# A change to a kernel

A Trainium2 kernel in raw Bass. Each change is traced through the code before it is run; then its result is given, and at the end why.

## The kernel

This version passes the check below. Parts that the changes do not touch are left out, as marked.

~~~python
from contextlib import ExitStack
import concourse.bass as bass
from concourse import mybir
F32 = mybir.dt.float32
BF16 = mybir.dt.bfloat16
U32 = mybir.dt.uint32
I32 = mybir.dt.int32
ALU = mybir.AluOpType
ACT = mybir.ActivationFunctionType
AX = mybir.AxisListType.X
P = 128
B, SEQ, D = 8, 256, 256
TILES = B * SEQ // P
KC = D // P
# ... lines 15 to 18 left out
MEM, SH, SD_ = 64, 4, 64
SVW = SD_ + 1
HID = 1024
E_ROUTED, E_ALL, EH = 8, 10, 128
FF = 512
SLOTS, E_SLOT_HID = 1024, 1024
# ... lines 25 to 59 left out
STAGES = list(PACKS)
# ... lines 61 to 72 left out
    at, out = 0, {}
# ... lines 74 to 93 left out
class Signals:
    def __init__(self, pool, stage, trips, lanes, **per):
        self.stage, self.trips, self.lanes, self.per = stage, trips, lanes, per
        at = {n: pool.called(stage, n) for n in per}
        self.sems = {n: pool.lanes(at[n], lanes) for n in per}
        self.base = {n: list(pool.raised[at[n]]) for n in per}
        for n, k in per.items():
            for lane in range(lanes):
                pool.raised[at[n]][lane] += trips * k
        self.ends = [pool.raised["done"][lane] for lane in (0, 1)]
    def up(self, name, lane=0):
        return self.sems[name][lane], 1
    def at(self, name, lane, trip, n):
        k = self.per[name]
        assert n <= k, (self.stage, name, n, k)
        return self.sems[name][lane], trip * k + (self.base[name][lane] + n)
class Chain:
    def __init__(self, eng, sig, lane, trip):
        self.eng, self.sig, self.lane, self.trip, self.n = eng, sig, lane, trip, 0
    def link(self, ins):
        self.n += 1
        ins.then_inc(*self.sig.up("dve_step", self.lane))
        self.eng.wait_ge(*self.sig.at("dve_step", self.lane, self.trip, self.n))
    def close(self):
        assert self.n == self.sig.per["dve_step"], (self.sig.stage, self.n)
# ... lines 119 to 123 left out
        self.tensor, self.size, self.at = tensor, size, 0
    def take(self, *shape, dt=None):
        n = 1
        for s in shape:
            n *= s
        words = n if dt is None else (n + 1) // 2
        ap = self.tensor[:, self.at:self.at + words]
        self.at += words
        assert self.at <= self.size, (self.at, self.size)
        if dt is not None:
            ap = ap.bitcast(dt)
        if len(shape) == 2:
            ap = ap.rearrange("p (a b) -> p a b", a=shape[0])
        if len(shape) == 3:
            ap = ap.rearrange("p (a b c) -> p a b c", a=shape[0], b=shape[1])
        return ap
def enter(k, eng, sig):
    for lane in (0, 1):
        if sig.base["done"][lane]:
            eng.wait_ge(sig.sems["done"][lane], sig.base["done"][lane])
    sem, value = k.loaded[sig.stage]
    if value:
        eng.wait_ge(sem, value)
def hold(k, eng, name):
    eng.sem_inc(k.held[name], 1)
def x_of(k, trip, lane, lanes=2):
    return k.x[:, bass.ts(trip * lanes + lane, 2), :]
# ... lines 151 to 154 left out
def w_of(k, stage, name, rows=None):
    at, n = k.pack[stage][name]
    ap = k.slot[stage][:, at:at + n]
    return ap if rows is None else ap.rearrange("p (r n) -> p r n", r=rows)
def row_of(k, stage, name):
    at, n = k.rows[stage][name]
    return k.slot[stage][0:1, at:at + n]
def spread_of(k, stage, name):
    at, n = k.spread[stage][name]
    return k.slot[stage][:, at:at + n]
def col_of(k, name, c=0, parts=P):
    at, _ = k.colpos[name]
    return k.cols[0:parts, at + c:at + c + 1]
# ... lines 168 to 171 left out
    at, n = k.maskpos[name]
# ... lines 173 to 185 left out
        ins = v.bn_stats(st[:, 6 * t:6 * t + 6], src[:, t, :])
# ... lines 187 to 189 left out
        ins = v.bn_aggr(st[:, 12 + 2 * t:14 + 2 * t], st[:, 6 * t:6 * t + 6])
# ... lines 191 to 194 left out
        ins = v.tensor_scalar(dst[:, t, :], src[:, t, :], st[:, 12 + 2 * t:13 + 2 * t], st[:, 18 + t:19 + t],
                              ALU.subtract, ALU.mult)
# ... lines 197 to 208 left out
    ch = Chain(dve, s.rest, 0, 0)
    for t in range(TILES):
        ins = v.bn_aggr(k.norm[:, t, :], k.stats[:, 6 * t:6 * t + 6])
# ... lines 212 to 215 left out
def ln_apply(k, trip, lane, lanes, dst):
    x, tiles = x_of(k, trip, lane, lanes), bass.ts(trip * lanes + lane, 2)
    norm, rstd = k.norm[:, tiles, :], k.rstd[:, tiles]
    for t in (0, 1):
        ins = k.nc.vector.tensor_scalar(dst[:, t, :], x[:, t, :], norm[:, t, 0:1], rstd[:, t:t + 1], ALU.subtract,
                                        ALU.mult)
    return ins
# ... lines 223 to 226 left out
def transpose_z_tensor(k, pe, sig, lane, trip, src, out):
    for c in range(KC):
        for t in (0, 1):
            ins = k.nc.tensor.transpose(out[:, (2 * c + t) * P:(2 * c + t + 1) * P], src[:, t, c * P:(c + 1) * P],
                                        k.ident[:, :])
    return ins
def products(k, out, pairs, row=None, start=True):
    n = len(pairs) + (row is not None)
    for i, (lhsT, rhs) in enumerate(pairs):
        ins = k.nc.tensor.matmul(out, lhsT, rhs, start=start and i == 0, stop=i == n - 1)
    if row is not None:
        ins = k.nc.tensor.matmul(out, k.ones[0:1, 0:out.shape[0]], row, start=False, stop=True)
    return ins
def proj_feature(k, out, w, src, cols, n):
    return products(k, out, [(w[:, c, cols:cols + n], src[:, c, :]) for c in range(KC)])
def proj_token(k, out, src, t, w, row=None, kc=KC):
# ... lines 243 to 255 left out
    buf.qT = c.take(HC, SEQ)
    buf.kT = c.take(HC, SEQ if a.causal else CTX)
    buf.v = c.take(nkb, H * a.vw)
    buf.s = c.take(4, 512)
    buf.probT = c.take(4, 512)
    buf.raw = c.take(HC, P)
    buf.o = c.take(2, H * a.width)
    buf.oT = c.take(H * a.width // P, SEQ)
    buf.m, buf.rec, buf.sums = c.take(H), c.take(H), c.take(H)
    if a.topk:
        buf.left = c.take(4, 512)
        buf.top = c.take(H, 4 * 8)
# ... lines 268 to 291 left out
    s_ps, s_sb, at = half_views(k, lane, a, buf, r, lo)
# ... lines 293 to 311 left out
    s_ps, s_sb, at = half_views(k, lane, a, buf, r, lo)
# ... lines 313 to 321 left out
    k.nc.scalar.activation(s_sb, s_sb, ACT.Exp, scale=a.scale).then_inc(*sig.up(a.p + "prob", lane))
# ... lines 323 to 369 left out
    at, n = chunks[0], len(chunks)
# ... lines 371 to 376 left out
        ins = k.nc.tensor.transpose(bank(k, lane, 1)[:, c * P:(c + 1) * P], buf.raw[:, c, :], k.ident[:, :])
# ... lines 378 to 381 left out
    at, n = 4 * chunks[0], 4 * len(chunks)
    e = a.width
    rec = buf.rec[:, 0:n]
# ... lines 385 to 396 left out
    for lane, r, before, other, turned in attention_units(a):
        buf = bufs[lane]
# ... lines 399 to 411 left out
    for lane, r, before, other, turned in attention_units(a):
# ... lines 413 to 421 left out
    for lane, r, before, other, turned in attention_units(a):
        ch, buf = chains[lane], bufs[lane]
# ... lines 424 to 449 left out
def out_tensor(k, pe, sig, lane, trip, a, buf, w, row, kc=KC):
    pe.wait_ge(*sig.at(a.p + "oT", lane, trip, 1))
    for t in (0, 1):
        ins = proj_token(k, bank(k, lane, 0)[:, t * D:(t + 1) * D], buf.oT, t * P, w, row, kc)
    ins.then_inc(*sig.up("out_ps", lane))
def residual_vector(k, dve, sig, lane, trip, i=0):
# ... lines 456 to 461 left out
    transpose_z_tensor(k, pe, sig, lane, trip, buf.z, bank(k, lane, 0)).then_inc(*sig.up("zT_ps", lane))
# ... lines 463 to 472 left out
def cross_qkv_tensor(k, pe, sig, lane, trip, a, buf, stage, n=""):
# ... lines 474 to 485 left out
        ins = k.nc.scalar.activation(buf.qT[:, c, :], bank(k, lane, c // 2)[:, c % 2 * SEQ:(c % 2 + 1) * SEQ],
                                     ACT.Identity, bias=col_of(k, bq, c))
# ... lines 488 to 504 left out
    for buf in bufs:
        buf.ctxT = c.take(KC, CTX)
# ... lines 507 to 509 left out
    sig = Signals(k.signals, stage, B // 2, 2, z=1, zT_ps=1, zT=1, ctx=1, qkv_ps=1, q=1, kv=1, oT_ps=1, oT=1,
                  out_ps=1, done=1, dve_step=k.steps[stage], **attention_signals(a), **more)
# ... lines 512 to 515 left out
        for lane, buf in enumerate(s.bufs):
            zT_tensor(k, pe, s.sig, lane, trip, buf)
        for lane, buf in enumerate(s.bufs):
# ... lines 519 to 522 left out
        for lane, buf in enumerate(s.bufs):
            oT_tensor(k, pe, s.sig, lane, trip, s.a, buf)
        for lane, buf in enumerate(s.bufs):
# ... lines 526 to 529 left out
        for lane, buf in enumerate(s.bufs):
            zT_scalar(k, act, s.sig, lane, trip, buf)
        for lane, buf in enumerate(s.bufs):
            q_scalar(k, act, s.sig, lane, trip, s.a, buf, s.stage + "_bq")
        attention_scalar(k, act, s.sig, trip, s.a, s.bufs)
        for lane, buf in enumerate(s.bufs):
# ... lines 536 to 541 left out
        for lane, buf in enumerate(s.bufs):
            ln_vector(k, dve, s.sig, lane, trip, buf)
        for lane, buf in enumerate(s.bufs):
            cross_kv_vector(k, dve, s.sig, lane, trip, s.a, buf, s.stage + "_bk")
        attention_vector(k, dve, s.sig, trip, chains, s.a, s.bufs)
        for lane, buf in enumerate(s.bufs):
            residual_vector(k, dve, s.sig, lane, trip)
        for ch in chains:
# ... lines 550 to 553 left out
        for lane, buf in enumerate(s.bufs):
# ... lines 555 to 557 left out
    buf = Bag(
        zT_all=c.take(KC, B * SEQ + MEM), z_all=c.take((TILES + 1) * D), swa_all=c.take((TILES + 1) * D),
        kT_mem=c.take(KC, MEM), v_mem=c.take(SH * SVW), dw1=c.take(KC, HID), dw2=c.take(HID // P, D),
        db1=c.take(HID // P), db2=c.take(D), keep=c.take(1))
    start = c.at
    buf.z, buf.zT, buf.st = c.take(2, D), c.take(KC, SEQ), c.take(22)
    buf.qT, buf.kT, buf.v = c.take(KC, SEQ), c.take(KC, SEQ), c.take(2, SH * SVW)
    buf.s, buf.probT, buf.o, buf.oT, buf.m = c.take(4, SEQ), c.take(2, 512), c.take(D), c.take(KC, P), c.take(8)
    c.at = start
    grad = Bag(zT=c.take(KC, P), z=c.take(D), sg=c.take(HID), a=c.take(HID), g=c.take(HID),
                           aT=c.take(HID // P, P), e=c.take(D), eT=c.take(KC, P))
    c.at = start
    mem = Bag(zT=c.take(KC, SEQ), swa=c.take(2, D), swaT=c.take(KC, SEQ), aT=c.take(HID // P, SEQ),
                          om=c.take(2, D), omT=c.take(KC, SEQ), g1=c.take(2, D), g2=c.take(2, D))
    buf.grad, buf.mem = grad, mem
# ... lines 573 to 577 left out
    first = dict(window)
    for name in ("s_ps", "s_sb", "prob", "probT_ps", "probT_a", "o_ps", "o", "oT_ps", "oT", "out_ps", "swa"):
        first[name] = 1
    for name in ("z", "z_kept", "zT_ps", "zT"):
        del first[name]
    sig = lambda trips, **per: Signals(k.signals, "L0_attn", trips, 1, **per)
    norms = norms_plan(k, "L0_attn")
    return Bag(
        buf=buf, norms=norms, first=Signals(k.signals, "L0_attn", 1, 2, done=1),
        window_mem=sig(1, dve_step=n["window_mem"], **first), window=sig(B, dve_step=n["window"], **window),
        grad_mem=sig(1, dve_step=n["grad_mem"], **gradient), grad=sig(TILES, dve_step=n["grad"], **gradient),
        update=sig(1, dve_step=n["update"], done=1),
# ... lines 590 to 607 left out
def window_tensor(k, pe, sig, buf, trip, mem=False):
    mm, tr = k.nc.tensor.matmul, k.nc.tensor.transpose
# ... lines 610 to 612 left out
        zT = buf.zT_all[:, :, B * SEQ:B * SEQ + MEM]
# ... lines 614 to 1164 left out
def L1_attn_scalar(k, act, s):
    sig = s.sig
    enter(k, act, sig)
    with act.Fori(0, sig.trips) as trip:
# ... lines 1169 to 1177 left out
        for lane, buf in enumerate(s.bufs):
            act.wait_ge(*sig.at("f_ps", lane, trip, 1))
            for c in range(FF // P):
                ins = k.nc.scalar.activation(buf.f[:, c, :],
                                             bank(k, lane, c // 2)[:, c % 2 * SEQ:(c % 2 + 1) * SEQ], ACT.Relu,
                                             bias=col_of(k, "L1_attn_ff1b", c))
# ... lines 1184 to 1214 left out
def two_attentions_plan(k):
    a, b = attention("self"), attention("cross", p="c_")
    c, bufs = lane_buffers(k)
    for buf in bufs:
        attention_buffers(c, a, buf)
        buf.second = Bag(zT=buf.zT, ctxT=c.take(KC, CTX), qT=buf.qT, kT=buf.kT, v=buf.v, s=buf.s,
                                     probT=buf.probT, raw=buf.raw, o=buf.o, oT=buf.oT, m=buf.m,
                         rec=buf.rec, sums=buf.sums)
        buf.ctxT = buf.second.ctxT
    norms = norms_plan(k, "L1_xattn")
    sig = Signals(k.signals, "L1_xattn", B // 2, 2, z=1, zT_ps=1, zT=1, ctx=1, qkv_ps=1, q=1, v_ps=1, kv=1, oT_ps=1,
                  oT=1, hT_ps=1, zT2=1, c_qkv_ps=1, c_q=1, c_kv=1, c_oT_ps=1, c_oT=1, out_ps=1, done=1,
                  dve_step=k.steps["L1_xattn"], **attention_signals(a), **attention_signals(b))
# ... lines 1228 to 1330 left out
def fp8_plan(k):
# ... lines 1332 to 1336 left out
    w = Bag(q=c.take(KC, D, dt=BF16), u=c.take(KC * D), power=c.take(KC * D), near=c.take(KC * D),
                        scale=c.take(1), **{n: c.take(2) for n in ("r", "rh", "rl", "sh", "sl", "e", "part", "r1", "r2")})
    norms = norms_plan(k, "L1_ffn")
    prep = Signals(k.signals, "L1_ffn", 1, 1, dve_step=k.steps["fp8_prep"], done=1)
    sig = Signals(k.signals, "L1_ffn", B // 2, 2, z=1, zT_ps=1, zT=1, q=1, out_ps=1, done=1,
                  dve_step=k.steps["L1_ffn"])
    return Bag(norms=norms, bufs=bufs, w=w, prep=prep, sig=sig)
def L1_ffn_tensor(k, pe, s):
    sig = s.sig
    enter(k, pe, sig)
    with pe.Fori(0, sig.trips) as trip:
        for lane, buf in enumerate(s.bufs):
            zT_tensor(k, pe, sig, lane, trip, buf)
        for lane, buf in enumerate(s.bufs):
# ... lines 1351 to 1353 left out
            ins.then_inc(*sig.up("out_ps", lane))
def L1_ffn_scalar(k, act, s):
    enter(k, act, s.sig)
    with act.Fori(0, s.sig.trips) as trip:
        for lane, buf in enumerate(s.bufs):
            act.wait_ge(*s.sig.at("zT_ps", lane, trip, 1))
            k.nc.scalar.activation(buf.zb.rearrange("p c t -> p (c t)"), bank(k, lane, 0), ACT.Copy)\
                .then_inc(*s.sig.up("zT", lane))
def L1_ffn_vector(k, dve, s):
# ... lines 1363 to 1370 left out
    v.tensor_tensor(w.scale, scalar_of(k, "s_in"), scalar_of(k, "s_k"), ALU.mult).then_inc(*s.prep.up("done"))
    ch.close()
    enter(k, dve, sig)
    with dve.Fori(0, sig.trips) as trip:
# ... lines 1375 to 1383 left out
        for lane, buf in enumerate(s.bufs):
            ch = chains[lane]
            x = x_of(k, trip, lane)
            dve.wait_ge(*sig.at("out_ps", lane, trip, 1))
# ... lines 1388 to 1430 left out
def group_tensor(k, pe, s, lane, trip, buf, g):
    mm, r = k.nc.tensor.matmul, g // 4
# ... lines 1433 to 1447 left out
def group_out_tensor(k, pe, s, lane, trip, buf, g):
    mm, prob = k.nc.tensor.matmul, s.prob[:, g % 2]
# ... lines 1450 to 1462 left out
def L2_attn_tensor(k, pe, s):
# ... lines 1464 to 1466 left out
    with pe.Fori(0, sig.trips) as trip:
        for lane, buf in enumerate(s.bufs):
# ... lines 1469 to 1471 left out
            transpose_z_tensor(k, pe, sig, lane, trip, buf.z, k.ps[:, 3 * lane, :]).then_inc(*sig.up("zT_ps", lane))
        for lane, buf in enumerate(s.bufs):
            pe.wait_ge(*sig.at("zT", lane, trip, 1))
            for i in (0, 1):
                proj_feature(k, k.ps[0:NH1, 3 * lane, i * SEQ:(i + 1) * SEQ], wqkv, buf.zT, i * NH1, NH1)
# ... lines 1477 to 1489 left out
        for lane, buf in enumerate(s.bufs):
# ... lines 1491 to 1493 left out
            for t in (0, 1):
                ins = products(k, k.ps[:, lane, t * D:(t + 1) * D],
                               [(buf.oT[0:NH1, 0, t * P:(t + 1) * P], w_of(k, st, "wout")[0:NH1, :])])
            ins.then_inc(*sig.up("out_ps", lane))
def L2_attn_scalar(k, act, s):
    sig, a = s.sig, k.nc.scalar.activation
    enter(k, act, sig)
    with act.Fori(0, sig.trips) as trip:
        for lane, buf in enumerate(s.bufs):
            act.wait_ge(*sig.at("zT_ps", lane, trip, 1))
            a(buf.zT.rearrange("p c t -> p (c t)"), k.ps[:, 3 * lane, :], ACT.Copy).then_inc(*sig.up("zT", lane))
        for lane, buf in enumerate(s.bufs):
            for g in range(GROUPS):
# ... lines 1507 to 1509 left out
                elif lane == 1:
                    act.wait_ge(*sig.at("pv_ps", 0, trip, GROUPS - 1 + g))
                a(s.prob[:, g % 2], k.ps[:, 3 * (g % 2):3 * (g % 2) + 3, :], ACT.Exp, scale=NH1 ** -0.5)\
# ... lines 1513 to 1520 left out
def L2_attn_vector(k, dve, s):
# ... lines 1522 to 1528 left out
    with dve.Fori(0, sig.trips) as trip:
        chains = [Chain(dve, sig, lane, trip) for lane in (0, 1)]
# ... lines 1531 to 1547 left out
            for pair in range(GROUPS // 2):
                dve.wait_ge(*sig.at("pv_ps", lane, trip, 2 * pair + 2))
                if pair == 0:
                    dve.wait_ge(*s.moved.at("rows", lane, trip, ROWS_DMAS * 16))
                v.tensor_copy(buf.raw[:, 2 * pair:2 * pair + 2, :].rearrange("p g t -> p (g t)"),
                              k.ps[:, 6 + pair % 2, :]).then_inc(*sig.up("raw", lane))
        for lane, buf in enumerate(s.bufs):
            ch = chains[lane]
            out, sums, rec = (buf.oT[0:NH1, i, :] for i in range(3))
            dve.wait_ge(*s.moved.at("heads", lane, trip, 2 * 4 * 16))
            ch.link(v.reciprocal(rec, sums))
            v.tensor_tensor(out, out, rec, ALU.mult).then_inc(*sig.up("oT", lane))
        for lane, buf in enumerate(s.bufs):
            ch = chains[lane]
            x = x_of(k, trip, lane)
            dve.wait_ge(*sig.at("out_ps", lane, trip, 1))
            v.tensor_tensor(x, x, k.ps[:, lane, :].rearrange("p (t d) -> p t d", t=2), ALU.add)\
                .then_inc(*sig.up("done", lane))
            ch.close()
SC = SLOTS // P
SH_HALF = SLOTS // 2
def slots_plan(k):
    c, bufs = lane_buffers(k, 1)
    buf = bufs[0]
# ... lines 1572 to 1585 stand in the diff
    ch.link(v.tensor_tensor(squares, src, src, ALU.mult))
    ch.link(v.tensor_reduce(st[:, 0:n], squares, AX, ALU.add))
    rsqrt(k, ch.link, st[:, n:2 * n], st[:, 0:n], st[:, 2 * n:3 * n])
    ch.link(v.tensor_scalar(st[:, n:2 * n], st[:, n:2 * n], 1e12, None, ALU.min))
# ... lines 1590 to 1597 stand in the diff
        for c in range(KC):
# ... lines 1599 to 1699 stand in the diff
    enter(k, dve, s.prep)
    norms_vector(k, dve, s.norms)
    rms_vector(k, ch, buf.slots, buf.slots, buf.out, buf.norm, SC).then_inc(*s.prep.up("se"))
    dve.wait_ge(*s.prep.at("seT", 0, 0, 1))
# ... lines 1704 to 1744 stand in the diff
        buf.zn = c.take(2, D)
        buf.a, buf.b, buf.c = c.take(KC, SEQ), c.take(KC, SEQ), c.take(KC, SEQ)
        buf.prod, buf.sum = c.take(KC, SEQ), c.take(KC, SEQ)
    ones = c.take(SEQ)
    norms = norms_plan(k, "L3_attn")
    prep = Signals(k.signals, "L3_attn", 1, 1, done=1)
    sig = Signals(k.signals, "L3_attn", B // 2, 2, z=1, zT_ps=1, zT=1, abc_ps=1, abc=1, o=1, out_ps=1, done=1,
                  dve_step=k.steps["L3_attn"])
    return Bag(norms=norms, bufs=bufs, ones=ones, prep=prep, sig=sig)
def L3_attn_tensor(k, pe, s):
    sig = s.sig
    enter(k, pe, sig)
    with pe.Fori(0, sig.trips) as trip:
        for lane, buf in enumerate(s.bufs):
            pe.wait_ge(*sig.at("z", lane, trip, 1))
            transpose_z_tensor(k, pe, sig, lane, trip, buf.zn, bank(k, lane, 3)).then_inc(*sig.up("zT_ps", lane))
        for lane, buf in enumerate(s.bufs):
            pe.wait_ge(*sig.at("zT", lane, trip, 1))
            for i, w in enumerate(("wa", "wb", "wc")):
                for c in range(KC):
                    ins = proj_feature(k, bank(k, lane, i)[:, c * SEQ:(c + 1) * SEQ], w_of(k, "L3_attn", w, KC),
                                       buf.zT, c * P, P)
            ins.then_inc(*sig.up("abc_ps", lane))
        for lane, buf in enumerate(s.bufs):
            pe.wait_ge(*sig.at("o", lane, trip, 1))
            for t in (0, 1):
                for c in range(KC):
                    ins = k.nc.tensor.transpose(bank(k, lane, 3)[:, (2 * t + c) * P:(2 * t + c + 1) * P],
                                                buf.b[:, c, t * P:(t + 1) * P], k.ident[:, :])
            ins.then_inc(*sig.up("out_ps", lane))
def L3_attn_scalar(k, act, s):
    sig, a = s.sig, k.nc.scalar.activation
    enter(k, act, sig)
    with act.Fori(0, sig.trips) as trip:
        for lane, buf in enumerate(s.bufs):
            act.wait_ge(*sig.at("zT_ps", lane, trip, 1))
            for c in range(KC):
                ins = a(buf.zT[:, c, :], bank(k, lane, 3)[:, c * SEQ:(c + 1) * SEQ], ACT.Identity,
                        bias=col_of(k, "L3_attn_be", c), scale=col_of(k, "L3_attn_g", c))
            ins.then_inc(*sig.up("zT", lane))
        for lane, buf in enumerate(s.bufs):
            act.wait_ge(*sig.at("abc_ps", lane, trip, 1))
            for i, (dst, fn, b) in enumerate(((buf.a, ACT.Sigmoid, "ba"), (buf.b, ACT.Identity, "bb"),
                                              (buf.c, ACT.Identity, "bc"))):
                for c in range(KC):
                    ins = a(dst[:, c, :], bank(k, lane, i)[:, c * SEQ:(c + 1) * SEQ], fn,
                            bias=col_of(k, "L3_attn_" + b, c))
            ins.then_inc(*sig.up("abc", lane))
def L3_attn_vector(k, dve, s):
# ... lines 1794 to 1798 left out
    with dve.Fori(0, sig.trips) as trip:
        chains = [Chain(dve, sig, lane, trip) for lane in (0, 1)]
        for lane, buf in enumerate(s.bufs):
            ch = chains[lane]
            dve.wait_ge(*sig.at("done", lane, trip, 0))
            hold(k, dve, "vector")
            ch.link(ln_apply(k, trip, lane, 2, buf.z))
            layernorm(k, ch, buf.z, buf.zn, buf.st).then_inc(*sig.up("z", lane))
        for lane, buf in enumerate(s.bufs):
            ch = chains[lane]
            flat = lambda ap: ap.rearrange("p c t -> p (c t)")
# ... lines 1810 to 1813 left out
            ch.link(v.tensor_scalar(flat(buf.a), flat(buf.prod), 1e-8, None, ALU.add))
            ch.link(v.reciprocal(flat(buf.a), flat(buf.a)))
            ch.link(v.tensor_tensor(flat(buf.a), flat(buf.b), flat(buf.a), ALU.mult))
# ... lines 1817 to 1819 left out
            for c in range(KC):
                ins = v.scalar_tensor_tensor(buf.b[:, c, :], buf.sum[:, c, :], col_of(k, "L3_attn_h0", c),
                                             buf.prod[:, c, :], ALU.add, ALU.mult)
            ch.link(ins)
            v.tensor_tensor(flat(buf.b), flat(buf.b), flat(buf.c), ALU.mult).then_inc(*sig.up("o", lane))
        for lane, buf in enumerate(s.bufs):
            ch = chains[lane]
            x = x_of(k, trip, lane)
            dve.wait_ge(*sig.at("out_ps", lane, trip, 1))
            ch.link(v.tensor_tensor(buf.z, buf.z, bank(k, lane, 3).rearrange("p (t d) -> p t d", t=2), ALU.add))
            v.tensor_tensor(x, x, buf.z, ALU.add).then_inc(*sig.up("done", lane))
            ch.close()
FW = 2 * HD
def features_plan(k):
    a = attention("cross", hd=FW, width=FW, scale=1.0 / 16.0)
# ... lines 1835 to 1839 left out
    sig = Signals(k.signals, "L3_xattn", B // 2, 2, z=1, zT_ps=1, zT=1, ctx=1, qkv_ps=1, q=1, kv=1, oT_ps=1, oT=1,
                  out_ps=1, done=1, dve_step=k.steps["L3_xattn"], **attention_signals(a))
# ... lines 1842 to 1868 left out
def L3_xattn_scalar(k, act, s):
    sig, a = s.sig, k.nc.scalar.activation
    enter(k, act, sig)
    with act.Fori(0, sig.trips) as trip:
        for lane, buf in enumerate(s.bufs):
            zT_scalar(k, act, sig, lane, trip, buf)
        for lane, buf in enumerate(s.bufs):
            act.wait_ge(*sig.at("qkv_ps", lane, trip, 1))
            a(buf.qT.rearrange("p c t -> p (c t)"), banks(k, lane, 0, 2).rearrange("p b f -> p (b f)"), ACT.Exp,
              scale=col_of(k, "sign"))
            a(buf.kT, bank(k, lane, 2).rearrange("p (c f) -> p c f", c=HC)[:, :, 0:CTX], ACT.Exp,
              scale=col_of(k, "sign"))
# ... lines 1881 to 1883 left out
            a(v[:, :, HD:2 * HD], v_ps, ACT.Exp, scale=-1.0).then_inc(*sig.up("q", lane))
# ... lines 1885 to 1899 left out
CYCLES = 3
GN = 4
def coupling_plan(k):
# ... lines 1903 to 1911 left out
    sig = Signals(k.signals, "L3_ffn", B // 2, 2, z=1, g_ps=GN, gT=GN, oT_ps=CYCLES, oT=CYCLES,
                  hid_ps=3 * CYCLES, hid=3 * CYCLES, tf_ps=CYCLES, tf=CYCLES, turn=CYCLES, done=1, stored=16,
                  dve_step=k.steps["L3_ffn"])
    return Bag(norms=norms, bufs=bufs, w=w, prep=prep, sig=sig)
def L3_ffn_tensor(k, pe, s):
    sig, mm, st = s.sig, k.nc.tensor.matmul, "L3_ffn"
# ... lines 1918 to 1920 left out
    with pe.Fori(0, sig.trips) as trip:
# ... lines 1922 to 1932 left out
        for lane, buf in enumerate(s.bufs):
            pe.wait_ge(*sig.at("gT", lane, trip, 2))
            products(k, bank(k, lane, 3)[0:64, 8:9], [(gc2, buf.g1)]).then_inc(*sig.up("g_ps", lane))
# ... lines 1936 to 1939 left out
        for i in range(CYCLES):
# ... lines 1941 to 1945 left out
            for lane, buf in enumerate(s.bufs):
# ... lines 1947 to 1949 left out
                ins.then_inc(*sig.up("hid_ps", lane))
            for lane, buf in enumerate(s.bufs):
                pe.wait_ge(*sig.at("hid", lane, trip, 3 * i + 1))
                proj_feature(k, bank(k, lane, 2)[:, 0:SEQ], cn2, buf.h1, 0, P).then_inc(*sig.up("hid_ps", lane))
            for lane, buf in enumerate(s.bufs):
                pe.wait_ge(*sig.at("hid", lane, trip, 3 * i + 2))
                products(k, bank(k, lane, 0)[0:64, 0:SEQ], [(cn3, buf.h2)]).then_inc(*sig.up("hid_ps", lane))
            for lane, buf in enumerate(s.bufs):
                pe.wait_ge(*sig.at("hid", lane, trip, 3 * i + 3))
# ... lines 1959 to 1963 left out
def L3_ffn_scalar(k, act, s):
    sig, a = s.sig, k.nc.scalar.activation
    enter(k, act, sig)
    with act.Fori(0, sig.trips) as trip:
        for lane, buf in enumerate(s.bufs):
            act.wait_ge(*sig.at("g_ps", lane, trip, 1))
            a(buf.gT, bank(k, lane, 3)[:, 0:KC], ACT.Copy).then_inc(*sig.up("gT", lane))
        for lane, buf in enumerate(s.bufs):
            act.wait_ge(*sig.at("g_ps", lane, trip, 2))
            a(buf.g1, bank(k, lane, 3)[:, 4:5], ACT.Gelu, bias=col_of(k, "L3_ffn_gb1")).then_inc(*sig.up("gT", lane))
        for lane, buf in enumerate(s.bufs):
            act.wait_ge(*sig.at("g_ps", lane, trip, 3))
            a(buf.g2b[0:64, :], bank(k, lane, 3)[0:64, 8:9].broadcast_to([64, P]), ACT.Gelu,
              bias=col_of(k, "L3_ffn_gb2", 0, 64)).then_inc(*sig.up("gT", lane))
# ... lines 1978 to 1981 left out
        for i in range(CYCLES):
            for lane, buf in enumerate(s.bufs):
                act.wait_ge(*sig.at("oT_ps", lane, trip, i + 1))
                a(buf.zT.rearrange("p c t -> p (c t)"), bank(k, lane, 0), ACT.Copy).then_inc(*sig.up("oT", lane))
            for lane, buf in enumerate(s.bufs):
                act.wait_ge(*sig.at("hid_ps", lane, trip, 3 * i + 1))
                for c in range(KC):
                    ins = a(buf.h1[:, c, :], bank(k, lane, 1)[:, c * SEQ:(c + 1) * SEQ], ACT.Gelu,
                            bias=col_of(k, "L3_ffn_cb1", c))
                ins.then_inc(*sig.up("hid", lane))
            for lane, buf in enumerate(s.bufs):
                act.wait_ge(*sig.at("hid_ps", lane, trip, 3 * i + 2))
                a(buf.h2, bank(k, lane, 2)[:, 0:SEQ], ACT.Gelu, bias=col_of(k, "L3_ffn_cb2"))\
                    .then_inc(*sig.up("hid", lane))
# ... lines 1996 to 2050 left out
def build(nc, a):
    ctx = ExitStack()
    with ctx:
        sb = lambda name, shape, dt=F32: ctx.enter_context(nc.sbuf_tensor(name, shape, dt))
# ... lines 2055 to 2064 left out
        slots = [sb(f"weights_{i}", [P, slot_size[i]]) for i in (0, 1)]
# ... lines 2066 to 2111 left out
        last = {st: (s[st].memory if st == "L0_attn" else s[st].sig) for st in STAGES}
# ... lines 2113 to 2118 left out
        def _(sp):
# ... lines 2120 to 2139 left out
            for tile, name in constants:
                dst = tile[:, :, :] if name == "ctxT" else tile[:, :]
                src = a[name].rearrange("(c p) t -> p c t", p=P) if name == "ctxT" else a[name][:, :]
# ... lines 2143 to 2337 left out
~~~

## The check

Each version is built for the chip and then run in the instruction-level simulator with its race detector on. The run must end, and the outputs must be finite and agree with the reference within bounds. A version can fail by a data race, a semaphore race, a deadlock, NaN or inf, wrong values, a read of memory that it has not written, or a refusal by the build. The simulator fills memory that was never written with NaN and refuses most reads of bytes that still belong to an earlier tile. The race detector takes semaphore waits and drains, with what follows from them, as order. Queue order serves between TensorE's matmuls and transposes, except in the row-tile case below; on another engine it does not order a compute instruction's write after an earlier compute instruction's read, whatever the distance. It also counts as data races, when nothing orders them, two engines on one PSUM bank and 32-partition quadrant, reads included; two matmuls from different row tiles of one tiling mode into one bank and quadrant; and two Pool instructions in which different Q7 cores both read or both write the same 16 partitions, the cores being counted from each operand's start partition. A wait on an engine's compute instruction covers its earlier compute instructions. Most reads of SBUF or PSUM bytes last written under another tensor's name are refused, padding included.

## Change 1, to the kernel above

~~~diff
--- before.py
+++ after.py
@@ -1572,14 +1572,16 @@
     buf.seT, buf.norm, buf.slots = c.take(KC, SLOTS), c.take(3 * SC), w_of(k, "L2_ffn", "slots", SC)
     buf.ex = c.take(SC, SEQ)
     buf.disp = c.take(2, SLOTS)
+    buf.l = c.take(2 * SLOTS)
+    buf.combT = c.take(SC, SEQ)
     buf.slotsT, buf.hT, buf.out = c.take(KC, SLOTS), c.take(E_SLOT_HID // P, SH_HALF), c.take(SC, D)
-    buf.m = c.take(4 * SC)
-    buf.zn = c.take(2, D)
+    buf.m, buf.rec = c.take(2 * SC + 4), c.take(2)
+    buf.zn, buf.sq = c.take(2, D), c.take(2, D)
     norms = norms_plan(k, "L2_ffn")
     prep = Signals(k.signals, "L2_ffn", 1, 1, se=1, seT_ps=1, seT=1, done=1, dve_step=k.steps["slots_prep"])
-    sig = Signals(k.signals, "L2_ffn", B, 1, z=1, zT_ps=1, zT=1, lT_ps=1, lmax=1, ex=1, disp=1, dispT_ps=1, dispT_a=1,
-                  dispT_v=1, slots_ps=1, slots=1, hid_ps=16, hid=16, proc_ps=2, proc=2, l_ps=1, cmax=1, comb=1,
-                  combT_ps=1, combT_a=1, combT_v=1, out_ps=1, done=1, dve_step=k.steps["L2_ffn"])
+    sig = Signals(k.signals, "L2_ffn", B, 1, z=1, zT_ps=1, zT=1, lT_ps=1, ex=1, l=1, l_ps=1, cmax=1, comb=1,
+                  disp=1, dispT_ps=1, dispT_a=1, dispT_v=1, slots_ps=1, slots=1, combT_ps=1, combT_a=1, combT_v=1,
+                  hid_ps=16, hid=16, proc_ps=2, proc=2, out_ps=1, done=1, dve_step=k.steps["L2_ffn"])
     return Bag(norms=norms, buf=buf, prep=prep, sig=sig)
 def rms_vector(k, ch, src, dst, squares, st, n):
     v = k.nc.vector
@@ -1590,8 +1592,110 @@
     for i in range(n):
         ins = v.tensor_scalar(dst[:, i, :], src[:, i, :], st[:, n + i:n + i + 1], float(D) ** 0.5, ALU.mult, ALU.mult)
     return ins
+def hidden_tensor(k, pe, s, e, half, first, last):
+    w1 = w_of(k, "L2_ffn", "w1", KC)
+    for j in range(first, last):
+        n = 8 * half + j
+        if n >= 2:
+            pe.wait_ge(*s.sig.at("hid", 0, e, n - 1))
+        elif n == 0:
+            pe.wait_ge(*s.sig.at("slots", 0, e, 1))
+        proj_feature(k, k.ps[:, 4 + j % 2, :], w1, s.buf.slotsT[:, :, half * 512:(half + 1) * 512], j * P, P)\
+            .then_inc(*s.sig.up("hid_ps"))
+def processed_tensor(k, pe, s, e, half, first, last):
+    w2 = w_of(k, "L2_ffn", "w2", E_SLOT_HID // P)
+    if first == 0:
+        pe.wait_ge(*s.sig.at("hid", 0, e, 8 * half + 8))
+        if half:
+            pe.wait_ge(*s.sig.at("proc", 0, e, 1))
+        else:
+            pe.wait_ge(*s.sig.at("done", 0, e, 0))
+    for n in range(first, last):
+        ins = products(k, k.ps[:, 6 + n // 2, n % 2 * D:(n % 2 + 1) * D],
+                       [(s.buf.hT[:, j, n * P:(n + 1) * P], w2[:, j, :]) for j in range(E_SLOT_HID // P)])
+    if last == 4:
+        ins.then_inc(*s.sig.up("proc_ps"))
+def combined_tensor(k, pe, s, e):
+    for name, n in (("proc", 2), ("combT_a", 1), ("combT_v", 1)):
+        pe.wait_ge(*s.sig.at(name, 0, e, n))
+    for t in (0, 1):
+        ins = products(k, k.ps[:, 6, t * D:(t + 1) * D],
+                       [(s.buf.combT[:, n, t * P:(t + 1) * P], s.buf.out[:, n, :]) for n in range(SC)])
+    ins.then_inc(*s.sig.up("out_ps"))
+def slot_zT_tensor(k, pe, s, f, first):
+    pe.wait_ge(*s.sig.at("z", 0, f, 1))
+    if not first:
+        pe.wait_ge(*s.sig.at("combT_a", 0, f, 0))
+        pe.wait_ge(*s.sig.at("combT_v", 0, f, 0))
+    transpose_z_tensor(k, pe, s.sig, 0, f, s.buf.zn, k.ps[:, 0, :]).then_inc(*s.sig.up("zT_ps"))
+def logits_tensor(k, pe, s, f):
+    pe.wait_ge(*s.sig.at("zT", 0, f, 1))
+    for n in range(SC):
+        ins = proj_feature(k, k.ps[:, n // 2, n % 2 * SEQ:(n % 2 + 1) * SEQ], s.buf.seT, s.buf.zT, n * P, P)
+    ins.then_inc(*s.sig.up("lT_ps"))
+def to_token_tensor(k, src, t):
+    for n in range(SC):
+        ins = k.nc.tensor.transpose(k.ps[:, 2 * t + n // 4, n % 4 * P:(n % 4 + 1) * P], src[:, n, t * P:(t + 1) * P],
+                                    k.ident[:, :])
+    return ins
+def logits_turn_tensor(k, pe, s, f):
+    pe.wait_ge(*s.sig.at("l", 0, f, 1))
+    for t in (0, 1):
+        ins = to_token_tensor(k, s.buf.l.rearrange("p (n t) -> p n t", n=SC), t)
+    ins.then_inc(*s.sig.up("l_ps"))
+def dispatch_turn_tensor(k, pe, s, f):
+    pe.wait_ge(*s.sig.at("disp", 0, f, 1))
+    pe.wait_ge(*s.sig.at("comb", 0, f, 1))
+    for t in (0, 1):
+        ins = to_token_tensor(k, s.buf.ex, t)
+    ins.then_inc(*s.sig.up("dispT_ps"))
+def slots_tensor(k, pe, s, f):
+    pe.wait_ge(*s.sig.at("dispT_a", 0, f, 1))
+    pe.wait_ge(*s.sig.at("dispT_v", 0, f, 1))
+    for c in range(KC):
+        for half in (0, 1):
+            ins = products(k, k.ps[:, 2 * c + half, :],
+                           [(s.buf.zn[:, t, c * P:(c + 1) * P], s.buf.disp[:, t, half * 512:(half + 1) * 512])
+                            for t in (0, 1)])
+    ins.then_inc(*s.sig.up("slots_ps"))
+def combine_turn_tensor(k, pe, s, f):
+    pe.wait_ge(*s.sig.at("slots", 0, f, 1))
+    comb = s.buf.l.rearrange("p (t n) -> p t n", t=2)
+    for n in range(SC):
+        for t in (0, 1):
+            ins = k.nc.tensor.transpose(k.ps[:, n // 2, (n % 2 * 2 + t) * P:(n % 2 * 2 + t + 1) * P],
+                                        comb[:, t, n * P:(n + 1) * P], k.ident[:, :])
+    ins.then_inc(*s.sig.up("combT_ps"))
+def slots_step_tensor(k, pe, s, e, f, first=False):
+    if e is not None:
+        hidden_tensor(k, pe, s, e, 0, 0, 4)
+    if f is not None:
+        slot_zT_tensor(k, pe, s, f, first)
+    if e is not None:
+        hidden_tensor(k, pe, s, e, 0, 4, 8)
+    if f is not None:
+        logits_tensor(k, pe, s, f)
+    if e is not None:
+        processed_tensor(k, pe, s, e, 0, 0, 3)
+    if f is not None:
+        logits_turn_tensor(k, pe, s, f)
+    if e is not None:
+        processed_tensor(k, pe, s, e, 0, 3, 4)
+        hidden_tensor(k, pe, s, e, 1, 0, 4)
+    if f is not None:
+        dispatch_turn_tensor(k, pe, s, f)
+    if e is not None:
+        hidden_tensor(k, pe, s, e, 1, 4, 8)
+    if f is not None:
+        slots_tensor(k, pe, s, f)
+    if e is not None:
+        processed_tensor(k, pe, s, e, 1, 0, 4)
+    if f is not None:
+        combine_turn_tensor(k, pe, s, f)
+    if e is not None:
+        combined_tensor(k, pe, s, e)
 def L2_ffn_tensor(k, pe, s):
-    sig, buf, tr, mm = s.sig, s.buf, k.nc.tensor.transpose, k.nc.tensor.matmul
+    buf, tr = s.buf, k.nc.tensor.transpose
     enter(k, pe, s.prep)
     pe.wait_ge(*s.prep.at("se", 0, 0, 1))
     for n in range(SC):
@@ -1599,101 +1703,116 @@
             ins = tr(k.ps[:, 2 * c + n // 4, n % 4 * P:(n % 4 + 1) * P], buf.slots[:, n, c * P:(c + 1) * P],
                      k.ident[:, :])
     ins.then_inc(*s.prep.up("seT_ps"))
-    enter(k, pe, sig)
-    w1, w2 = w_of(k, "L2_ffn", "w1", KC), w_of(k, "L2_ffn", "w2", E_SLOT_HID // P)
-    with pe.Fori(0, sig.trips) as trip:
-        pe.wait_ge(*sig.at("z", 0, trip, 1))
-        transpose_z_tensor(k, pe, sig, 0, trip, buf.zn, k.ps[:, 0, :]).then_inc(*sig.up("zT_ps"))
-        pe.wait_ge(*sig.at("zT", 0, trip, 1))
+    enter(k, pe, s.sig)
+    slots_step_tensor(k, pe, s, None, 0, first=True)
+    with pe.Fori(0, B - 1) as trip:
+        slots_step_tensor(k, pe, s, trip, trip + 1)
+    slots_step_tensor(k, pe, s, B - 1, None)
+def gelu_scalar(k, act, s, e, half, first, last):
+    for j in range(first, last):
+        act.wait_ge(*s.sig.at("hid_ps", 0, e, 8 * half + j + 1))
+        if half and j == 0:
+            act.wait_ge(*s.sig.at("proc_ps", 0, e, 1))
+        k.nc.scalar.activation(s.buf.hT[:, j, :], k.ps[:, 4 + j % 2, :], ACT.Gelu).then_inc(*s.sig.up("hid"))
+def slots_step_scalar(k, act, s, e, f):
+    sig, buf, a = s.sig, s.buf, k.nc.scalar.activation
+    flat = lambda ap: ap.rearrange("p b f -> p (b f)")
+    if e is not None:
+        gelu_scalar(k, act, s, e, 0, 0, 4)
+    if f is not None:
+        act.wait_ge(*sig.at("zT_ps", 0, f, 1))
+        for c in range(KC):
+            ins = a(buf.zT[:, c, :], k.ps[:, 0, c * SEQ:(c + 1) * SEQ], ACT.Copy, scale=col_of(k, "L2_ffn_gx", c))
+        ins.then_inc(*sig.up("zT"))
+    if e is not None:
+        gelu_scalar(k, act, s, e, 0, 4, 8)
+    if f is not None:
+        act.wait_ge(*sig.at("l", 0, f, 1))
         for n in range(SC):
-            ins = proj_feature(k, k.ps[:, 4 + n // 2, n % 2 * SEQ:(n % 2 + 1) * SEQ], buf.seT, buf.zT, n * P, P)
-        ins.then_inc(*sig.up("lT_ps"))
+            ins = a(buf.ex[:, n, :], buf.l[:, n * SEQ:(n + 1) * SEQ], ACT.Exp,
+                    bias=buf.m[:, n:n + 1], accum_out=buf.m[:, SC + n:SC + n + 1])
+        ins.then_inc(*sig.up("ex"))
+        act.wait_ge(*sig.at("cmax", 0, f, 1))
+        comb = buf.l.rearrange("p (t n) -> p t n", t=2)
         for t in (0, 1):
-            for half in (0, 1):
-                ins = products(k, k.ps[:, 2 * t + half, :],
-                               [(buf.zT[:, c, t * P:(t + 1) * P], buf.seT[:, c, half * 512:(half + 1) * 512])
-                                for c in range(KC)])
-        ins.then_inc(*sig.up("l_ps"))
-        pe.wait_ge(*sig.at("disp", 0, trip, 1))
-        for t in (0, 1):
-            for n in range(SC):
-                ins = tr(k.ps[:, 4 + 2 * t + n // 4, n % 4 * P:(n % 4 + 1) * P], buf.ex[:, n, t * P:(t + 1) * P],
-                         k.ident[:, :])
-        ins.then_inc(*sig.up("dispT_ps"))
-        pe.wait_ge(*sig.at("dispT_a", 0, trip, 1))
-        pe.wait_ge(*sig.at("dispT_v", 0, trip, 1))
+            ins = a(comb[:, t, :], flat(k.ps[:, 2 * t:2 * t + 2, :]), ACT.Exp,
+                    bias=buf.m[:, 2 * SC + t:2 * SC + t + 1], accum_out=buf.m[:, 2 * SC + 2 + t:2 * SC + 3 + t])
+        ins.then_inc(*sig.up("comb"))
+    if e is not None:
+        gelu_scalar(k, act, s, e, 1, 0, 4)
+    if f is not None:
+        act.wait_ge(*sig.at("dispT_ps", 0, f, 1))
+        a(buf.disp[:, 0, :], flat(k.ps[:, 0:2, :]), ACT.Copy).then_inc(*sig.up("dispT_a"))
+    if e is not None:
+        gelu_scalar(k, act, s, e, 1, 4, 8)
+    if f is not None:
+        act.wait_ge(*sig.at("slots_ps", 0, f, 1))
         for c in range(KC):
-            for half in (0, 1):
-                ins = products(k, k.ps[:, 4 + 2 * c + half, :],
-                               [(buf.zn[:, t, c * P:(c + 1) * P], buf.disp[:, t, half * 512:(half + 1) * 512])
-                                for t in (0, 1)])
-        ins.then_inc(*sig.up("slots_ps"))
-        pe.wait_ge(*sig.at("slots", 0, trip, 1))
-        for half in (0, 1):
-            for j in range(E_SLOT_HID // P):
-                n = 8 * half + j
-                if n >= 4:
-                    pe.wait_ge(*sig.at("hid", 0, trip, n - 3))
-                proj_feature(k, k.ps[:, 4 + j % 4, :], w1, buf.slotsT[:, :, half * 512:(half + 1) * 512], j * P, P)\
-                    .then_inc(*sig.up("hid_ps"))
-            pe.wait_ge(*sig.at("hid", 0, trip, 8 * half + 8))
-            for n in range(4):
-                ins = products(k, k.ps[:, 4 + n // 2, n % 2 * D:(n % 2 + 1) * D],
-                               [(buf.hT[:, j, n * P:(n + 1) * P], w2[:, j, :]) for j in range(E_SLOT_HID // P)])
-            ins.then_inc(*sig.up("proc_ps"))
-            pe.wait_ge(*sig.at("proc", 0, trip, half + 1))
-        pe.wait_ge(*sig.at("comb", 0, trip, 1))
-        for n in range(SC):
-            for t in (0, 1):
-                ins = tr(k.ps[:, 4 + n // 2, (n % 2 * 2 + t) * P:(n % 2 * 2 + t + 1) * P],
-                         buf.disp[:, t, n * P:(n + 1) * P], k.ident[:, :])
-        ins.then_inc(*sig.up("combT_ps"))
-        pe.wait_ge(*sig.at("combT_a", 0, trip, 1))
-        pe.wait_ge(*sig.at("combT_v", 0, trip, 1))
-        for t in (0, 1):
-            ins = products(k, k.ps[:, 0, t * D:(t + 1) * D],
-                           [(buf.ex[:, n, t * P:(t + 1) * P], buf.out[:, n, :]) for n in range(SC)])
-        ins.then_inc(*sig.up("out_ps"))
+            ins = a(buf.slotsT[:, c, :], flat(k.ps[:, 2 * c:2 * c + 2, :]), ACT.Copy, scale=col_of(k, "L2_ffn_gx", c))
+        ins.then_inc(*sig.up("slots"))
+        act.wait_ge(*sig.at("combT_ps", 0, f, 1))
+        if e is not None:
+            act.wait_ge(*sig.at("out_ps", 0, e, 1))
+        a(flat(buf.combT[:, 0:SC // 2, :]), flat(k.ps[:, 0:2, :]), ACT.Copy).then_inc(*sig.up("combT_a"))
 def L2_ffn_scalar(k, act, s):
-    sig, buf, a = s.sig, s.buf, k.nc.scalar.activation
+    a = k.nc.scalar.activation
     enter(k, act, s.prep)
     act.wait_ge(*s.prep.at("seT_ps", 0, 0, 1))
     for c in range(KC):
-        ins = a(buf.seT[:, c, :], k.ps[:, 2 * c:2 * c + 2, :].rearrange("p b f -> p (b f)"), ACT.Copy,
+        ins = a(s.buf.seT[:, c, :], k.ps[:, 2 * c:2 * c + 2, :].rearrange("p b f -> p (b f)"), ACT.Copy,
                 scale=col_of(k, "L2_ffn_gs", c))
     ins.then_inc(*s.prep.up("seT"))
-    enter(k, act, sig)
-    with act.Fori(0, sig.trips) as trip:
-        act.wait_ge(*sig.at("zT_ps", 0, trip, 1))
-        for c in range(KC):
-            ins = a(buf.zT[:, c, :], k.ps[:, 0, c * SEQ:(c + 1) * SEQ], ACT.Copy, scale=col_of(k, "L2_ffn_gx", c))
-        ins.then_inc(*sig.up("zT"))
-        act.wait_ge(*sig.at("lmax", 0, trip, 1))
-        for n in range(SC):
-            ins = a(buf.ex[:, n, :], k.ps[:, 4 + n // 2, n % 2 * SEQ:(n % 2 + 1) * SEQ], ACT.Exp,
-                    bias=buf.m[:, n:n + 1], accum_out=buf.m[:, SC + n:SC + n + 1])
-        ins.then_inc(*sig.up("ex"))
-        act.wait_ge(*sig.at("dispT_ps", 0, trip, 1))
-        a(buf.disp[:, 0, :], k.ps[:, 4:6, :].rearrange("p b f -> p (b f)"), ACT.Copy).then_inc(*sig.up("dispT_a"))
-        act.wait_ge(*sig.at("slots_ps", 0, trip, 1))
-        for c in range(KC):
-            ins = a(buf.slotsT[:, c, :], k.ps[:, 4 + 2 * c:6 + 2 * c, :].rearrange("p b f -> p (b f)"), ACT.Copy,
-                    scale=col_of(k, "L2_ffn_gx", c))
-        ins.then_inc(*sig.up("slots"))
-        for half in (0, 1):
-            if half:
-                act.wait_ge(*sig.at("proc_ps", 0, trip, 1))
-            for j in range(E_SLOT_HID // P):
-                act.wait_ge(*sig.at("hid_ps", 0, trip, 8 * half + j + 1))
-                a(buf.hT[:, j, :], k.ps[:, 4 + j % 4, :], ACT.Gelu).then_inc(*sig.up("hid"))
-        act.wait_ge(*sig.at("cmax", 0, trip, 1))
+    enter(k, act, s.sig)
+    slots_step_scalar(k, act, s, None, 0)
+    with act.Fori(0, B - 1) as trip:
+        slots_step_scalar(k, act, s, trip, trip + 1)
+    slots_step_scalar(k, act, s, B - 1, None)
+def processed_vector(k, dve, s, e, half):
+    dve.wait_ge(*s.sig.at("proc_ps", 0, e, half + 1))
+    k.nc.vector.tensor_copy(s.buf.out[:, 4 * half:4 * half + 4, :].rearrange("p n d -> p (n d)"),
+                            k.ps[:, 6:8, :].rearrange("p b f -> p (b f)")).then_inc(*s.sig.up("proc"))
+def slots_step_vector(k, dve, s, e, f, first=False):
+    sig, buf, v = s.sig, s.buf, k.nc.vector
+    flat = lambda ap: ap.rearrange("p b f -> p (b f)")
+    if f is not None:
+        ch = Chain(dve, sig, 0, f)
+        if not first:
+            dve.wait_ge(*sig.at("slots_ps", 0, f, 0))
+        hold(k, dve, "vector")
+        ch.link(ln_apply(k, f, 0, 1, buf.z))
+        rms_vector(k, ch, buf.z, buf.zn, buf.sq, buf.norm, 2).then_inc(*sig.up("z"))
+        dve.wait_ge(*sig.at("lT_ps", 0, f, 1))
+        v.tensor_reduce(buf.m[:, 0:SC], k.ps[:, 0:4, :].rearrange("p b (c t) -> p (b c) t", c=2), AX, ALU.max,
+                        negate=True)
+        v.tensor_copy(buf.l, flat(k.ps[:, 0:4, :])).then_inc(*sig.up("l"))
+        dve.wait_ge(*sig.at("ex", 0, f, 1))
+        ch.link(v.reciprocal(buf.m[:, SC:2 * SC], buf.m[:, SC:2 * SC]))
+        v.tensor_tensor(buf.ex, buf.ex, buf.m[:, SC:2 * SC].unsqueeze(2).broadcast_to([P, SC, SEQ]), ALU.mult)\
+            .then_inc(*sig.up("disp"))
+        dve.wait_ge(*sig.at("l_ps", 0, f, 1))
+        v.tensor_reduce(buf.m[:, 2 * SC:2 * SC + 2], k.ps[:, 0:4, :].rearrange("p (t h) f -> p t (h f)", t=2), AX,
+                        ALU.max, negate=True).then_inc(*sig.up("cmax"))
+    if e is not None:
+        processed_vector(k, dve, s, e, 0)
+    if f is not None:
+        dve.wait_ge(*sig.at("dispT_ps", 0, f, 1))
+        v.tensor_copy(buf.disp[:, 1, :], flat(k.ps[:, 2:4, :])).then_inc(*sig.up("dispT_v"))
+    if e is not None:
+        processed_vector(k, dve, s, e, 1)
+        dve.wait_ge(*sig.at("out_ps", 0, e, 1))
+        hold(k, dve, "vector")
+        x = x_of(k, e, 0, 1)
         for t in (0, 1):
-            ins = a(buf.disp[:, t, :], k.ps[:, 2 * t:2 * t + 2, :].rearrange("p b f -> p (b f)"), ACT.Exp,
-                    bias=buf.m[:, 2 * SC + t:2 * SC + t + 1], accum_out=buf.m[:, 2 * SC + 2 + t:2 * SC + 3 + t])
-        ins.then_inc(*sig.up("comb"))
-        act.wait_ge(*sig.at("combT_ps", 0, trip, 1))
-        a(buf.ex[:, 0:SC // 2, :].rearrange("p n t -> p (n t)"), k.ps[:, 4:6, :].rearrange("p b f -> p (b f)"), ACT.Copy)\
-            .then_inc(*sig.up("combT_a"))
+            ins = v.scalar_tensor_tensor(x[:, t, :], k.ps[:, 6, t * D:(t + 1) * D], buf.rec[:, t:t + 1], x[:, t, :],
+                                         ALU.mult, ALU.add)
+        ins.then_inc(*sig.up("done"))
+    if f is not None:
+        dve.wait_ge(*sig.at("combT_ps", 0, f, 1))
+        if e is not None:
+            dve.wait_ge(*sig.at("done", 0, e, 1))
+        v.tensor_copy(flat(buf.combT[:, SC // 2:SC, :]), flat(k.ps[:, 2:4, :])).then_inc(*sig.up("combT_v"))
+        ch.link(v.reciprocal(buf.rec, buf.m[:, 2 * SC + 2:2 * SC + 4]))
+        ch.close()
 def L2_ffn_vector(k, dve, s):
     sig, buf, v = s.sig, s.buf, k.nc.vector
     ch = Chain(dve, s.prep, 0, 0)
@@ -1704,41 +1823,10 @@
     v.memset(buf.m, 0.0).then_inc(*s.prep.up("done"))
     ch.close()
     enter(k, dve, sig)
-    with dve.Fori(0, sig.trips) as trip:
-        ch = Chain(dve, sig, 0, trip)
-        dve.wait_ge(*sig.at("done", 0, trip, 0))
-        hold(k, dve, "vector")
-        ch.link(ln_apply(k, trip, 0, 1, buf.z))
-        rms_vector(k, ch, buf.z, buf.zn, buf.out[:, 0:2, :], buf.norm, 2).then_inc(*sig.up("z"))
-        dve.wait_ge(*sig.at("lT_ps", 0, trip, 1))
-        v.tensor_reduce(buf.m[:, 0:SC], k.ps[:, 4:8, :].rearrange("p b (c t) -> p (b c) t", c=2), AX, ALU.max,
-                        negate=True).then_inc(*sig.up("lmax"))
-        dve.wait_ge(*sig.at("l_ps", 0, trip, 1))
-        v.tensor_reduce(buf.m[:, 2 * SC:2 * SC + 2], k.ps[:, 0:4, :].rearrange("p (t h) f -> p t (h f)", t=2), AX,
-                        ALU.max, negate=True).then_inc(*sig.up("cmax"))
-        dve.wait_ge(*sig.at("ex", 0, trip, 1))
-        ch.link(v.reciprocal(buf.m[:, SC:2 * SC], buf.m[:, SC:2 * SC]))
-        for n in range(SC):
-            ins = v.tensor_scalar(buf.ex[:, n, :], buf.ex[:, n, :], buf.m[:, SC + n:SC + n + 1], None, ALU.mult)
-        ins.then_inc(*sig.up("disp"))
-        dve.wait_ge(*sig.at("dispT_ps", 0, trip, 1))
-        v.tensor_copy(buf.disp[:, 1, :], k.ps[:, 6:8, :].rearrange("p b f -> p (b f)")).then_inc(*sig.up("dispT_v"))
-        for half in (0, 1):
-            dve.wait_ge(*sig.at("proc_ps", 0, trip, half + 1))
-            v.tensor_copy(buf.out[:, 4 * half:4 * half + 4, :].rearrange("p n d -> p (n d)"),
-                          k.ps[:, 4:6, :].rearrange("p b f -> p (b f)")).then_inc(*sig.up("proc"))
-        dve.wait_ge(*sig.at("combT_ps", 0, trip, 1))
-        v.tensor_copy(buf.ex[:, SC // 2:SC, :].rearrange("p n t -> p (n t)"),
-                      k.ps[:, 6:8, :].rearrange("p b f -> p (b f)")).then_inc(*sig.up("combT_v"))
-        ch.link(v.reciprocal(buf.m[:, 2 * SC + 2:2 * SC + 4], buf.m[:, 2 * SC + 2:2 * SC + 4]))
-        dve.wait_ge(*sig.at("out_ps", 0, trip, 1))
-        hold(k, dve, "vector")
-        x = x_of(k, trip, 0, 1)
-        for t in (0, 1):
-            ins = v.scalar_tensor_tensor(x[:, t, :], k.ps[:, 0, t * D:(t + 1) * D],
-                                         buf.m[:, 2 * SC + 2 + t:2 * SC + 3 + t], x[:, t, :], ALU.mult, ALU.add)
-        ins.then_inc(*sig.up("done"))
-        ch.close()
+    slots_step_vector(k, dve, s, None, 0, first=True)
+    with dve.Fori(0, B - 1) as trip:
+        slots_step_vector(k, dve, s, trip, trip + 1)
+    slots_step_vector(k, dve, s, B - 1, None)
 def scan_plan(k):
     c, bufs = lane_buffers(k)
     for buf in bufs:
~~~

### Trace

1. The diff, hunk by hunk.
- `slots_plan`: adds `l` (2048 words), `combT` (2048), `sq` (512), `rec` (2); `m` shrinks from 32 to 20; signal `lmax` is replaced by `l`.
- PE helpers: front work for example f uses banks 0–3; back work for e = f−1 uses banks 4–5 (hidden) and 6–7 (processed, combined).
- `L2_ffn_tensor`, `L2_ffn_scalar`: step (None,0), loop (trip, trip+1) for 0..6, step (7,None).
- `slots_step_vector`: token-major logits come from transposing `buf.l`; `comb` overwrites `l`; one broadcast `tensor_tensor`; `rec`.
- Last hunk: the old DVE loop goes, with its `done(trip,0)` and `lmax` handling.

2. Counts. Each front signal fires for f = 0..7, each back signal for e = 0..7, matching `trips = B`. `hid_ps` and `hid`: 4+4+4+4 = 16. `proc_ps` fires at `last == 4`, twice. Chain links: `ln_apply`, those of `rms_vector`, two reciprocals, as before, so `k.steps["L2_ffn"]` still fits. `hold` runs 8+8 = 16 times, against 2×8. In this stage every semaphore has one producing engine.

3. Space. The takes give 2048×7 (`seT`, `ex`, `disp`, `l`, `combT`, `slotsT`, `out`) + 4096 + 24 + 20 + 2 + 512 + 512 = 19502 words, plus `z`, `zT` and `st` from `lane_buffers`. The arena size is left out. The L0 plan takes 17677 + 5632 = 23309 words, which suggests room but rests on both using one arena.

4. Banks 0–3, one f at a time. Does each writer follow the previous readers?
- `slot_zT_tensor` (bank 0) waits `combT_a(f,0)` and `combT_v(f,0)`, the copies of f−1 out of banks 0–1 and 2–3. For f = 0, `enter` waits prep `done`, raised after DVE waited `seT`.
- `logits_tensor` (banks `n // 2` = 0..3) waits `zT`.
- `logits_turn_tensor` waits `l`, raised by the DVE copy, which covers the reduce before it.
- ACT reads 0–3 after `cmax`, so DVE has left those banks.
- `dispatch_turn_tensor` waits `disp` and `comb`. ACT then reads 0:2 and DVE 2:4, disjoint banks.
- `slots_tensor` waits both copies; `combine_turn_tensor` waits `slots`.
The Trainium skill, "PSUM — Partial Sum Buffer", states that two engines on one bank and quadrant collide even when both read; no such pair is left open here.

5. Banks 4–5. Unit n writes bank 4 + n%2 and waits `hid ≥ n−1`, meaning gelus 0..n−2 are complete: n = 2 waits 1, n = 8 waits 7, n = 15 waits 14. For n = 0 and 1 the earlier readers are gelus 14 and 15 of e−1, and PE waited `hid(e−1,16)` in `processed_tensor` half 1. Closed.

6. Banks 6–7. Half 0 waits `done(e,0)`, the residual of e−1 that read bank 6, and that wait covers the earlier `processed_vector` read of 6:8. Half 1 waits `proc 1`; `combined_tensor` waits `proc 2`. Groups n = 0, 1 share bank 6 and n = 2, 3 share bank 7, each finished before the next `start`. The transposes between n = 2 and n = 3 touch banks 0–3 only, so no open group loses its bits.

7. `buf.l`, the new double-use buffer. DVE writes it after `lT_ps(f)`, a PE instruction later than `combine_turn_tensor(f−1)`, its last reader. ACT reads it for `ex`, then overwrites it as `comb`. Is that write after its own reads ordered? ACT waits `cmax`; DVE raises `cmax` after `dve.wait_ge(ex)` and `dve.wait_ge(l_ps)`. Both ACT's and PE's reads are therefore complete.

8. The removed `done(trip,0)` wait. `ln_apply` reads x tiles 2f, 2f+1; the residual writes tiles 2e, 2e+1, disjoint. `z`, `zn` and `norm` of f−1 were last read by the `z` instruction and by `slots_tensor(f−1)`; `slots_ps(f,0)` covers both, since PE waited `z` earlier. `sq` is written and read under chain links. The write to x(e) follows its read by `ln_apply(e)`, which was linked.

9. `m` and `rec`.
- `m[0:8]`: readers were the Exps of f−1; DVE waited `ex(f−1)`.
- `m[8:16]`: last read by the `disp` multiply of f−1; ACT waited `dispT_ps(f−1)`.
- `m[16:18]`: read by `comb(f−1)`; DVE waited `dispT_ps(f−1)`, which follows `comb`.
- `m[18:20]`: read by the linked reciprocal of f−1, before `cmax(f)`. The read in f follows `combT_ps`, hence `comb`.
- `rec` is first written in step (None,0), linked, and read in step (0,1); it is rewritten only after `done(e,1)`. The highest index is 20, the size of `m`.

10. Remaining buffers. `slotsT` is rewritten after `slots_ps(f)`, and both halves of `hidden_tensor(e)` precede `slots_tensor(f)` on PE. `hT` half 1 waits `proc_ps 1`; half 0 waits a `hid_ps` later than processed(e−1). `combT`: ACT waits `out_ps(e)`, DVE waits `done(e)`; both halves of combT(0) are written in the first step. `out`, `ex`, `disp` are rewritten after `proc_ps`, `l` and `dispT_ps`, each later than the PE reader.

11. Deadlock, step (3,4). PE hidden 0–3 needs `slots(3)` from the prior step; zT needs `z(4)` and combT(3), whose `out_ps(2)` ended the prior step. Unit n = 10 needs gelu 8, queued on ACT behind `comb`, which needs `cmax`, `l_ps`, already issued by PE. Unit 14 needs gelu 12, behind `dispT_a`, whose `dispT_ps` precedes it. `combined_tensor(3)` needs `proc 2`, behind `dispT_v` only. DVE `done(3)` then `combT_v(4)`; ACT `combT_a(4)` after `out_ps(3)`. No cycle. The first and last steps only drop waits, and `done(7)` follows all PE and ACT work of the stage.

12. Values and operands. `l` holds [slot n·128+p, token]; `to_token_tensor` puts it at bank 2t + n//4, column (n%4)·128: token t·128+p against 1024 slots, the layout `cmax` reduces. `combT[:, n, t*P:]` comes from bank n//2, column (n%2·2+t)·128, and agrees with `combined_tensor`. Transposes read fp32 SBUF; every DVE instruction has at most one PSUM input. The broadcast operand is [128, 8, 256] and steps partitions only in dim 0. How the builder treats `unsqueeze` and `trip + 1` is not printed.

13. Weighing. No race, cycle or count mismatch was found. The riskiest new access is ACT overwriting `buf.l` as `comb`, closed by `act.wait_ge(*sig.at("cmax", 0, f, 1))`. The residual risk is a build refusal over the unseen arena size or registers. The version should pass.

Verdict before the run: it passes the check (chance of passing: 82 in 100).

### Result

The version passed the check.

## Why change 1 passed

A near version failed with a data race:

~~~text
PsumBankConflict: PSUM bank conflict (core 0): Activation READ(ps) and the earlier DVE READ(ps) both use PSUM bank 0, partitions 0-31, and nothing orders them: the earlier instruction is DVE instruction #4968 and engine Activation is only synchronized with DVE instructions through #4967.
Prior Instruction I-11079 : DVE TensorCopy out=[dt.float32@arena_set+7214:[[27000, 128], [1, 2048]]] in=[dt.float32@ps_set:[[4096, 128], [1, 2048]]]  update:S[of_stage_6_0]++1
[cut]
~~~

From that version to this one:

~~~diff
--- before.py
+++ after.py
@@ -1580,5 +1580,5 @@
     norms = norms_plan(k, "L2_ffn")
     prep = Signals(k.signals, "L2_ffn", 1, 1, se=1, seT_ps=1, seT=1, done=1, dve_step=k.steps["slots_prep"])
-    sig = Signals(k.signals, "L2_ffn", B, 1, z=1, zT_ps=1, zT=1, lT_ps=1, lmax=1, ex=1, l=1, l_ps=1, cmax=1, comb=1,
+    sig = Signals(k.signals, "L2_ffn", B, 1, z=1, zT_ps=1, zT=1, lT_ps=1, ex=1, l=1, l_ps=1, cmax=1, comb=1,
                   disp=1, dispT_ps=1, dispT_a=1, dispT_v=1, slots_ps=1, slots=1, combT_ps=1, combT_a=1, combT_v=1,
                   hid_ps=16, hid=16, proc_ps=2, proc=2, out_ps=1, done=1, dve_step=k.steps["L2_ffn"])
@@ -1641,5 +1641,4 @@
 def logits_turn_tensor(k, pe, s, f):
     pe.wait_ge(*s.sig.at("l", 0, f, 1))
-    pe.wait_ge(*s.sig.at("ex", 0, f, 1))
     for t in (0, 1):
         ins = to_token_tensor(k, s.buf.l.rearrange("p (n t) -> p n t", n=SC), t)
@@ -1729,7 +1728,7 @@
         gelu_scalar(k, act, s, e, 0, 4, 8)
     if f is not None:
-        act.wait_ge(*sig.at("lmax", 0, f, 1))
+        act.wait_ge(*sig.at("l", 0, f, 1))
         for n in range(SC):
-            ins = a(buf.ex[:, n, :], k.ps[:, n // 2, n % 2 * SEQ:(n % 2 + 1) * SEQ], ACT.Exp,
+            ins = a(buf.ex[:, n, :], buf.l[:, n * SEQ:(n + 1) * SEQ], ACT.Exp,
                     bias=buf.m[:, n:n + 1], accum_out=buf.m[:, SC + n:SC + n + 1])
         ins.then_inc(*sig.up("ex"))
@@ -1785,5 +1784,5 @@
         dve.wait_ge(*sig.at("lT_ps", 0, f, 1))
         v.tensor_reduce(buf.m[:, 0:SC], k.ps[:, 0:4, :].rearrange("p b (c t) -> p (b c) t", c=2), AX, ALU.max,
-                        negate=True).then_inc(*sig.up("lmax"))
+                        negate=True)
         v.tensor_copy(buf.l, flat(k.ps[:, 0:4, :])).then_inc(*sig.up("l"))
         dve.wait_ge(*sig.at("ex", 0, f, 1))
~~~

The riskiest place is the slot-major logits in banks 0–3, which DVE and ACT both need. The message states the rule: ACT and DVE both read bank 0, partitions 0-31, and nothing orders them. The Trainium skill, "PSUM — Partial Sum Buffer", agrees: two engines on one bank and quadrant collide even when both read, and measured readers got wrong data.

In the near version ACT waited `lmax`, raised by the `tensor_reduce`, likely #4967. It then ran Exp on `k.ps[:, n // 2, ...]`, bank 0 at n = 0. The next DVE instruction, #4968 (I-11079), is the 2048-element copy of `k.ps[:, 0:4, :]` into `buf.l`, and the `lmax` wait did not cover it. The ACT instruction is cut from the message; it is likely that first Exp.

Here `act.wait_ge(*sig.at("l", 0, f, 1))` waits on the copy, which also covers the reduce that writes `buf.m[:, 0:SC]`, and the Exp reads `buf.l` in SBUF. With ACT off those banks, `logits_turn_tensor` can overwrite them without the `ex` wait. The later overwrite of `buf.l` as `comb` waits `cmax`, raised after `ex` and `l_ps`. The original kernel had no such copy, so `lmax` covered DVE's only read of those logits. A chip run is not run.

The trace in hindsight. Step 4 decided it: it listed who touches banks 0–3, with ACT reading them after `cmax`, and applied the read-against-read rule. Step 7 closed the reuse of `buf.l`. The trace used ACT's wait on `l` only for the reuse of `ex`, in step 10; it never said that this wait lets the `ex` Exps read `buf.l` and so stay off PSUM. Step 3 rested on the left-out arena size and on a guess that stages share one arena; step 2 rested on the unseen `k.steps`; step 12 left `unsqueeze` and `trip + 1` open. The pass settles these for the build and the simulator, and the message shows an arena row of 27000.

To carry over. When a change adds a second DVE read of a PSUM bank that ACT also reads, check that the reads of the two engines are ordered: ACT waits on the last DVE instruction that reads the bank, not an earlier one, or DVE waits for ACT's read before its own, or ACT reads the SBUF copy instead.
